# A change to a kernel

A Trainium2 kernel in Tile. Each change is traced through the code before it is run; then its result is given, and at the end why.

## The kernel

This version passes the check below.

~~~python
from contextlib import ExitStack
import numpy as np
import concourse.bass as bass
import concourse.tile as tile
from concourse import mybir
from concourse.masks import make_identity
from concourse._compat import with_exitstack
F32 = mybir.dt.float32
AF = mybir.ActivationFunctionType
ALU = mybir.AluOpType
AX = mybir.AxisListType
P = 128
S = 56
C = 128
WS = 7
SS = 3
SE = S + SS
NH = 4
HD = C // NH
WT = WS * WS
NWR = S // WS
RT = WS * S
NT = S * S
NM = 32
FF = 512
NF = FF // P
TC = 2 * S
NCH = NT // TC
NG = NT // (8 * S)
GT = 8 * S
NL = 4 * S
JP = 64
HB = 512
HALVES = (slice(0, P // 2), slice(P // 2, P))
SQRT_S = float(np.sqrt(float(S)))
QS = HD ** (-0.5)
FF_GROUPS = (3 * P,) * 7 + (7 * JP,)
PW = JP + WT
CONV_BEGIN = NWR // 2 + 1
@with_exitstack
def swin_fourier_kernel(
    ctx: ExitStack,
    tc: tile.TileContext,
    x: bass.AP,
    rpb_rev: bass.AP,
    w_qkv_t: bass.AP,
    w_proj_t: bass.AP,
    b_proj: bass.AP,
    w0: bass.AP,
    w1: bass.AP,
    W1: bass.AP,
    b1: bass.AP,
    W2: bass.AP,
    b2: bass.AP,
    shift_mask: bass.AP,
    group_avg: bass.AP,
    dct: bass.AP,
    idct_w: bass.AP,
    idct_h: bass.AP,
    out: bass.AP,
):
    nc = tc.nc
    NB = x.shape[0]
    const = ctx.enter_context(tc.tile_pool(name="const", bufs=1))
    big = ctx.enter_context(tc.tile_pool(name="big", bufs=1))
    work = ctx.enter_context(tc.tile_pool(name="work", bufs=2))
    small = ctx.enter_context(tc.tile_pool(name="small", bufs=4))
    psum = ctx.enter_context(tc.tile_pool(name="psum", bufs=2, space=bass.MemoryType.PSUM))
    dram = ctx.enter_context(tc.tile_pool(name="dram", bufs=2, space=bass.MemoryType.DRAM))
    def bank(tag, bufs):
        return psum.tile([P, HB], F32, tag=tag, name=tag, bufs=bufs)
    def attn_bank():
        return bank("pa", 4)
    def conv_bank():
        return bank("pc", 4)
    def chunks_of(t, b, n0, n1):
        tok = t[b].rearrange("h w c -> (h w) c")
        wrap = (S - SS) // 2
        if n0 < wrap:
            e = min(n1, wrap)
            part = tok[SS * S + n0 * TC : SS * S + e * TC].rearrange("(n p) c -> p n c", p=TC)
            yield n0, e, slice(0, TC), part
        if n0 <= wrap < n1:
            yield wrap, wrap + 1, slice(0, S), t[b, S - 1].unsqueeze(1)
            yield wrap, wrap + 1, slice(S, TC), t[b, 0].unsqueeze(1)
        if n1 > wrap + 1:
            a = max(n0, wrap + 1)
            t0 = (2 * a + SS) % S * S
            part = tok[t0 : t0 + (n1 - a) * TC].rearrange("(n p) c -> p n c", p=TC)
            yield a, n1, slice(0, TC), part
    def load_image(b):
        t = big.tile([TC, NCH, C], F32, tag="xl", name="xl", bufs=2)
        h = NCH // 2
        for n0, n1 in ((0, h), (h, NCH)):
            for a, e, p, src in chunks_of(x, b, n0, n1):
                nc.sync.dma_start(t[p, a:e], src)
        return t
    xls = {0: load_image(0)}
    FIRST = ("gavg", "wqkv", "bproj")
    def const_load(shape, src, name):
        t = const.tile(shape, F32, tag=name, name=name)
        (nc.scalar if name in FIRST else nc.sync).dma_start(t, src)
        return t
    ident = const.tile([P, P], F32, tag="ident", name="ident")
    make_identity(nc, ident)
    ident_x = const.tile([TC, 2, SE], F32, tag="ident_x", name="ident_x")
    for r in range(2):
        nc.vector.tensor_copy(ident_x[:, r, :S], ident[:TC, r * S : (r + 1) * S])
        nc.vector.tensor_copy(ident_x[:, r, S:], ident[:TC, r * S : r * S + SS])
    gavg = const_load([P, P], group_avg, "gavg")
    wqkv = const_load([P, 3 * C], w_qkv_t, "wqkv")
    wproj = const_load([P, C], w_proj_t, "wproj")
    bproj = const_load([TC, C], b_proj.partition_broadcast(TC), "bproj")
    rpb = work.tile([P, 4, C], F32, tag="zT", name="rpb", bufs=4).rearrange("p n c -> p (n c)")
    rpb = rpb[:, : NH * WT].rearrange("p (h y x) -> p h y x", h=NH, y=WS)
    nc.vector.memset(rpb, 0.0)
    span = 2 * WS - 1
    with nc.allow_non_contiguous_dma(reason="relative position bias, once"):
        cols = work.tile([P, 4, C], F32, tag="zT", name="rpb_cols", bufs=4).rearrange("p n c -> p (n c)")
        cols = cols[:WS, : NH * span * WS].rearrange("p (h y x) -> p h y x", h=NH, y=span)
        for ix in range(WS):
            src = bass.AP(
                rpb_rev.tensor, rpb_rev.offset + WS - 1 - ix, [[span, NH * span], [1, WS]]
            )
            (nc.scalar if ix % 2 else nc.sync).dma_start(
                cols[ix : ix + 1].rearrange("p h y x -> p (h y) x"), src.unsqueeze(0)
            )
        for iy in range(WS):
            nc.sync.dma_start(
                rpb[iy * WS : (iy + 1) * WS], cols[:, :, WS - 1 - iy : span - iy]
            )
    nc.sync.dma_start(rpb[JP : JP + WT], rpb[0:WT])
    mask_sb = const.tile([P, 2, 2, WT], F32, tag="mask", name="mask")
    nc.vector.memset(mask_sb, 0.0)
    for hh in range(2):
        rows = slice(hh * JP, hh * JP + WT)
        for k, src in enumerate((shift_mask[:, 0, 0:WT], shift_mask[:, 2, JP : JP + WT])):
            nc.sync.dma_start(mask_sb[rows, :, k], src.rearrange("r p j -> p r j"))
    NP = NWR // 2
    bm = const.tile([P, 2, 2, NP, 2, WT], F32, tag="bm", name="bm")
    nc.gpsimd.memset(bm, 0.0)
    rpb_f = rpb.rearrange("p (t u) y x -> p t u (y x)", u=2)
    for r in range(2):
        for t in range(2):
            for half in range(2):
                rows = slice(half * JP, half * JP + WT)
                for k, p0, p1 in ((0, 0, NP - half), (1, NP - half, NP)):
                    for p in range(p0, p1):
                        nc.vector.tensor_tensor(
                            bm[rows, r, t, p],
                            rpb_f[rows, t],
                            mask_sb[rows, r, k].unsqueeze(1).to_broadcast([WT, 2, WT]),
                            ALU.add,
                        )
    dct_w = const_load([TC, 2 * NM], dct, "dct_w")
    dct_h = const.tile([TC, 2 * NM], F32, tag="dct_h", name="dct_h")
    for r in range(0, TC, S):
        nc.sync.dma_start(dct_h[r : r + S - SS], dct[r + SS : r + S])
        nc.sync.dma_start(dct_h[r + S - SS : r + S], dct[r : r + SS])
    idctw = const.tile([P, 2 * S], F32, tag="idctw", name="idctw")
    idcth = const.tile([P, S, 2], F32, tag="idcth", name="idcth")
    with nc.allow_non_contiguous_dma(reason="constant, once"):
        for blk in range(8):
            li = blk // 4
            ls = slice(blk * NM // 2, (blk + 1) * NM // 2)
            modes = slice(blk // 2 * NM + blk % 2, (blk // 2 + 1) * NM, 2)
            nc.sync.dma_start(idctw[ls], idct_w[modes, li * 2 * S : (li + 1) * 2 * S])
            src = idct_h.rearrange("p (h r) -> p h r", r=4)[modes, :, 2 * li : 2 * li + 2]
            nc.sync.dma_start(idcth[ls, : S - SS], src[:, SS:])
            nc.sync.dma_start(idcth[ls, S - SS :], src[:, :SS])
    idcth = idcth.rearrange("p h r -> p (h r)")
    w1sb = const_load([P, NM, C], w1, "w1sb")
    w0sb = const_load([P, NM, C], w0, "w0sb")
    wff1 = const_load([P, FF], W1, "wff1")
    b1sb = const_load([P, NF], b1.rearrange("(f p) -> p f", p=P), "b1sb")
    wff2 = const_load([P, NF, C], W2.rearrange("(f p) o -> p f o", p=P), "wff2")
    b2sb = const_load([P, C], b2.partition_broadcast(P), "b2sb")
    mhalf = const.tile([P, 1], F32, tag="mhalf", name="mhalf")
    nc.gpsimd.memset(mhalf, -0.5)
    gmean = const.tile([TC, P], F32, tag="gmean", name="gmean")
    nc.gpsimd.memset(gmean, 1.0 / (4 * NT))
    k_sb = [big.tile([P, 2, NWR, WT], F32, tag=f"k{i}", name=f"k{i}") for i in range(2)]
    heads = const.tile([P, 2], F32, tag="heads", name="heads")
    nc.vector.memset(heads, 0.0)
    for h in range(NH):
        nc.vector.memset(heads[h * HD : (h + 1) * HD, h % 2 : h % 2 + 1], 1.0)
    q_sb, v_sb, a_sb = [], [], []
    for i in range(2):
        q_sb.append(big.tile([P, RT + JP - WT], F32, tag=f"q{i}", name=f"q{i}"))
        nc.gpsimd.memset(q_sb[i], 0.0)
    for i in range(3):
        v_sb.append(big.tile([P, NWR // 2, C], F32, tag=f"v{i}", name=f"v{i}"))
    for i in range(2):
        a_sb.append(big.tile([P, NH, NP, JP], F32, tag=f"a{i}", name=f"a{i}"))
        nc.gpsimd.memset(a_sb[i], 0.0)
    class Image:
        pass
    def image_begin(b):
        im = Image()
        im.b = b
        im.x = xls.pop(b) if b in xls else load_image(b)
        im.xw, im.aT = {}, {}
        im.st = small.tile([P, NWR, 6], F32, tag="st0", name="st0", bufs=2)
        im.part = small.tile([TC, 2, C // 4, NWR], F32, tag="part", name="part", bufs=1)
        im.scr = dram.tile([S, S, C], F32, tag="scr", name="scr", bufs=3)
        return im
    def image_group(im, i):
        pt = attn_bank()
        pt4 = pt[:, : 8 * S].rearrange("p (j r s) -> p j r s", r=8, s=WS)
        for c in range(4):
            nc.tensor.transpose(
                pt4[:, :, 2 * c : 2 * c + 2],
                im.x[:, WS * i // 2 + c],
                ident_x[:, :, SS:].rearrange("p r (j s) -> p j r s", s=WS),
            )
        mine = pt4[:, :, i % 2 : i % 2 + WS].rearrange("p j r s -> p j (r s)")
        im.xw[i] = big.tile([P, RT + JP - WT], F32, tag="xw", name="xw", bufs=10)
        nc.gpsimd.memset(im.xw[i][:, RT:], 0.0)
        xw = im.xw[i][:, :RT]
        nc.scalar.copy(xw.rearrange("p (j t) -> p j t", t=WT), mine)
        nc.vector.bn_stats(im.st[:, i], xw)
        n0, n1 = WS * i // 2, WS * (i + 1) // 2
        piece = im.x[:, n0:n1]
        nc.gpsimd.tensor_tensor(
            piece, piece, bproj.unsqueeze(1).to_broadcast([TC, n1 - n0, C]), ALU.add
        )
    def image_norm(im):
        mv = small.tile([P, 2], F32, tag="mv", name="mv")
        nc.vector.bn_aggr(mv, im.st)
        yield
        pg = attn_bank()
        nc.tensor.matmul(pg[:, 0:1], lhsT=gavg, rhs=mv[:, 0:1], start=True, stop=True)
        gm = small.tile([P, 1], F32, tag="gm", name="gm")
        nc.vector.tensor_copy(gm, pg[:, 0:1])
        nc.vector.tensor_scalar(im.xw[0][:, RT : RT + 1], gm, -1.0, None, ALU.mult)
        d = small.tile([P, 1], F32, tag="d", name="d")
        nc.vector.tensor_tensor(d, mv[:, 0:1], gm, ALU.subtract)
        e = small.tile([P, 1], F32, tag="e", name="e")
        nc.vector.scalar_tensor_tensor(
            out=e, in0=d, scalar=d, in1=mv[:, 1:2], op0=ALU.mult, op1=ALU.add
        )
        yield
        pv = attn_bank()
        nc.tensor.matmul(pv[:, 0:1], lhsT=gavg, rhs=e, start=True, stop=True)
        ve = small.tile([P, 1], F32, tag="ve", name="ve")
        nc.vector.tensor_scalar(ve, pv[:, 0:1], 1e-5, None, ALU.add)
        rstd = small.tile([P, 1], F32, tag="rstd0", name="rstd0")
        nc.gpsimd.tensor_tensor(rstd, ve, mhalf, ALU.pow)
        nb = small.tile([P, 1], F32, tag="nb0", name="nb0")
        nc.vector.scalar_tensor_tensor(
            out=nb, in0=gm, scalar=-1.0, in1=rstd, op0=ALU.mult, op1=ALU.mult
        )
        im.w = work.tile([P, 3 * C], F32, tag="wn", name="wn")
        yield
        nc.scalar.mul(im.w, wqkv, rstd)
        pb = attn_bank()
        nc.tensor.matmul(pb[:, 0:1], lhsT=wqkv[:, 2 * C :], rhs=nb, start=True, stop=True)
        im.bias = small.tile([P, 5], F32, tag="bqkv", name="bqkv")
        nc.vector.tensor_copy(im.bias[:, 2:3], pb[:, 0:1])
        yield
    def attn_qk(im, i, r, first):
        n = RT if i else RT + 1
        q, k, src = q_sb[r % 2], k_sb[r % 2], im.xw[i][:, :n]
        pq = attn_bank()
        nc.tensor.matmul(pq[:, :n], lhsT=im.w[:, 0:C], rhs=src, start=True, stop=True)
        if i == 0:
            nc.scalar.mul(im.bias[:, 0:1], pq[:, RT:n], QS)
        nc.scalar.activation(
            q[:, :RT], pq[:, :RT], AF.Identity, bias=im.bias[:, 0:1], scale=QS
        )
        pk = attn_bank()
        nc.tensor.matmul(pk[:, :n], lhsT=im.w[:, C : 2 * C], rhs=src, start=True, stop=True)
        if i == 0:
            for u in range(2):
                nc.scalar.mul(im.bias[:, 3 + u : 4 + u], pk[:, RT:n], heads[:, u : u + 1])
        pk3 = pk[:, :RT].rearrange("p (w j) -> p w j", j=WT)
        nc.scalar.activation(
            k[:, 0], pk3, AF.Identity, bias=im.bias[:, 3:4], scale=heads[:, 0:1]
        )
        if first:
            nc.scalar.activation(
                k[:, 1], pk3, AF.Identity, bias=im.bias[:, 4:5], scale=heads[:, 1:2]
            )
        else:
            nc.vector.tensor_scalar(
                k[:, 1], pk3, heads[:, 1:2], im.bias[:, 4:5], ALU.mult, ALU.add
            )
    def attn_v(im, i, r):
        pv = attn_bank()
        for w in (0, 2, 1, 3, 4, 6, 5, 7):
            hs = HALVES[w // 2 % 2]
            j = w // 4 * 2 + w % 2
            nc.tensor.matmul(
                pv[hs, j * C : (j + 1) * C],
                lhsT=im.xw[i][:, w * WT : w * WT + JP],
                rhs=im.w[:, 2 * C : 3 * C],
                start=True,
                stop=True,
            )
        nc.scalar.copy(v_sb[r % 3].rearrange("j p c -> j (p c)"), pv)
    def attn_scores(im, i, r):
        q, k, a = q_sb[r % 2], k_sb[r % 2], a_sb[r % 2]
        ps = [attn_bank(), attn_bank()]
        for pr in range(NP):
            for hp in range(2):
                cs = HALVES[hp]
                for e in range(2):
                    w = 2 * pr + e
                    nc.tensor.matmul(
                        ps[hp][HALVES[e], pr * 2 * WT : (pr + 1) * 2 * WT],
                        lhsT=q[cs, w * WT : w * WT + JP],
                        rhs=k[cs, :, w],
                        start=True,
                        stop=True,
                    )
        for hp in range(2):
            nc.vector.tensor_tensor(
                a[:, 2 * hp : 2 * hp + 2, :, 0:WT].rearrange("p u w j -> p w u j"),
                ps[hp][:, :RT].rearrange("p (w u j) -> p w u j", u=2, j=WT),
                bm[:, i // (NWR - 1), hp],
                ALU.add,
            )
    def attn_max(r):
        a3 = a_sb[r % 2].rearrange("p t w j -> p (t w) j")[:, :, 0:WT]
        mx = small.tile([P, 2 * NWR], F32, tag="mx", name="mx")
        nc.vector.tensor_reduce(mx, a3, axis=AX.X, op=ALU.max)
        nc.gpsimd.tensor_tensor(
            a3, a3, mx.unsqueeze(2).to_broadcast([P, 2 * NWR, WT]), ALU.subtract
        )
    def attn_exp(r):
        a3 = a_sb[r % 2].rearrange("p t w j -> p (t w) j")[:, :, 0:WT]
        nc.scalar.activation(a3, a3, AF.Exp)
    def attn_divide(r):
        a3 = a_sb[r % 2].rearrange("p t w j -> p (t w) j")[:, :, 0:WT]
        sm = small.tile([P, 2 * NWR], F32, tag="sm", name="sm")
        nc.vector.tensor_reduce(sm, a3, axis=AX.X, op=ALU.add)
        rs = small.tile([P, 2 * NWR], F32, tag="rs", name="rs")
        nc.vector.reciprocal(rs, sm)
        nc.gpsimd.tensor_tensor(
            a3, a3, rs.unsqueeze(2).to_broadcast([P, 2 * NWR, WT]), ALU.mult
        )
    def attn_transpose(im, i, r):
        a = a_sb[r % 2]
        im.aT[i] = []
        for hf in range(2):
            pt = attn_bank()
            for h in range(NH):
                nc.tensor.transpose(
                    pt[:PW, h * P : h * P + PW],
                    a[:PW, h, 2 * hf : 2 * hf + 2].rearrange("p w j -> p (w j)")[:, :PW],
                    ident[:PW, :PW],
                )
            aT = work.tile([P, 4, P], F32, tag="aT", name="aT", bufs=4)
            src = pt[:PW].rearrange("p (m x) -> p m x", x=P)[:, :, :PW]
            if hf:
                nc.scalar.copy(aT[:PW, :, :PW], src)
            else:
                nc.vector.tensor_copy(aT[:PW, :, :PW], src)
            im.aT[i].append(aT)
    def attn_values(im, i, r):
        v = v_sb[r % 3]
        po = [attn_bank(), attn_bank()]
        HALF = RT // 2
        po4 = [p[:, :HALF].rearrange("p (r n s) -> p n r s", r=WS, s=WS) for p in po]
        for f in range(2):
            for e in range(2):
                for h in range(NH):
                    for u in range(2):
                        ks = slice(u * JP, u * JP + WT)
                        nc.tensor.matmul(
                            po4[u][h * HD : (h + 1) * HD, 2 * f + e],
                            lhsT=v[ks, 2 * f + e, h * HD : (h + 1) * HD],
                            rhs=im.aT[i][f][ks, h, e * JP : e * JP + WT],
                            start=True,
                            stop=True,
                        )
        if i % 2 == 0:
            im.oT = work.tile([P, 2 * RT], F32, tag="oT", name="oT", bufs=1)
        oT = im.oT
        oTr = oT[:, i % 2 * RT : (i % 2 + 1) * RT].rearrange("p (r x) -> p r x", x=S)
        for u in range(2):
            src = po[u][:, :HALF].rearrange("p (r f x) -> p r f x", r=WS, f=2)
            x0 = SS + u * 2 * WS
            if not u:
                dst = bass.AP(
                    oTr.tensor, oTr[:, :, x0:].offset, [oTr.ap[0], [S, WS], [4 * WS, 2], [1, 2 * WS]]
                )
                parts = [(dst, src)]
            else:
                n = S - 4 * WS - x0
                parts = [
                    (oTr[:, :, x0 : x0 + 2 * WS], src[:, :, 0]),
                    (oTr[:, :, S - n : S], src[:, :, 1, :n]),
                    (oTr[:, :, 0:SS], src[:, :, 1, n:]),
                ]
            for d, f in parts:
                if u:
                    nc.vector.tensor_scalar(d, f, im.bias[:, 2:3], None, ALU.add)
                else:
                    nc.scalar.activation(d, f, AF.Identity, bias=im.bias[:, 2:3])
    def attn_project(im, i):
        oT = im.oT
        n0, n1 = WS * i // 2, WS * (i + 1) // 2
        base = i // 2 * WS
        pp = attn_bank()
        for n in range(n0, n1):
            nc.tensor.matmul(
                pp[:TC, (n - n0) * C : (n - n0 + 1) * C],
                lhsT=oT[:, (n - base) * TC : (n - base + 1) * TC],
                rhs=wproj,
                start=True,
                stop=True,
            )
        piece = im.x[:, n0:n1]
        nc.vector.tensor_tensor(
            piece,
            pp[:TC, : (n1 - n0) * C].rearrange("p (n c) -> p n c", c=C),
            piece,
            ALU.add,
        )
        nc.sync.dma_start(
            im.scr[2 * n0 : 2 * n1].rearrange("(n r) w c -> (r w) n c", r=2), piece
        )
    def attn_sums(im, i):
        n0, n1 = WS * i // 2, WS * (i + 1) // 2
        piece = im.x[:, n0:n1]
        nc.vector.tensor_reduce(
            im.part[:, 0, :, i],
            piece.rearrange("p n (g c) -> p g n c", c=4),
            axis=AX.XY,
            op=ALU.add,
        )
        yield
        sq = work.tile([TC, 4, C], F32, tag="z", name="sq", bufs=3)[:, : n1 - n0]
        nc.scalar.activation(sq, piece, AF.Square)
        nc.vector.tensor_reduce(
            im.part[:, 1, :, i],
            sq.rearrange("p n (g c) -> p g n c", c=4),
            axis=AX.XY,
            op=ALU.add,
        )
        yield
    def fourier_stats(im):
        tot = small.tile([TC, 2, C // 4], F32, tag="tot", name="tot")
        nc.vector.tensor_reduce(
            tot.rearrange("p k g -> p (k g)"),
            im.part.rearrange("p k g i -> p (k g) i"),
            axis=AX.X,
            op=ALU.add,
        )
        yield
        pg = attn_bank()
        nc.tensor.matmul(
            pg[:, : C // 2],
            lhsT=gmean,
            rhs=tot.rearrange("p k g -> p (k g)"),
            start=True,
            stop=True,
        )
        own = small.tile([P, 2, C // 4], F32, tag="own", name="own", bufs=1)
        nc.vector.scalar_tensor_tensor(
            out=own,
            in0=pg[:, : C // 2].rearrange("p (k g) -> p k g", k=2),
            scalar=4.0,
            in1=gavg.rearrange("p (g c) -> p g c", c=4)[:, :, 0]
            .unsqueeze(1)
            .to_broadcast([P, 2, C // 4]),
            op0=ALU.mult,
            op1=ALU.mult,
        )
        ms = small.tile([P, 2], F32, tag="ms", name="ms")
        nc.vector.tensor_reduce(ms, own, axis=AX.X, op=ALU.add)
        nm2 = small.tile([P, 1], F32, tag="nm2", name="nm2")
        nc.vector.scalar_tensor_tensor(
            out=nm2, in0=ms[:, 0:1], scalar=-1.0, in1=ms[:, 0:1], op0=ALU.mult, op1=ALU.mult
        )
        ve = small.tile([P, 1], F32, tag="ve1", name="ve1")
        nc.vector.scalar_tensor_tensor(
            out=ve, in0=nm2, scalar=1e-5, in1=ms[:, 1:2], op0=ALU.add, op1=ALU.add
        )
        rstd = small.tile([P, 1], F32, tag="rstd1", name="rstd1")
        nc.gpsimd.tensor_tensor(rstd, ve, mhalf, ALU.pow)
        shift = small.tile([P, 1], F32, tag="shift", name="shift")
        nc.vector.scalar_tensor_tensor(
            out=shift, in0=ms[:, 0:1], scalar=-SQRT_S, in1=rstd, op0=ALU.mult, op1=ALU.mult
        )
        im.rstd, im.shift = rstd, shift
        im.zT, im.zscr = {}, {}
        yield
    CH = 7
    def transform(im, width, g):
        if g == 0:
            y = big.tile([P, NM * S + JP - S], F32, tag="y", name="y", bufs=2)
            nc.gpsimd.memset(y[:, NM * S :], 0.0)
            if width:
                im.yw = y
            else:
                im.yh = y
        y = im.yw if width else im.yh
        if width:
            tok = im.x[:, CH * g : CH * (g + 1)]
        else:
            tok = im.cols.pop(g)
        dct_sb = dct_w if width else dct_h
        py = conv_bank()
        for c in range(CH):
            for hs in HALVES:
                nc.tensor.matmul(
                    py[hs, c * 2 * NM : (c + 1) * 2 * NM],
                    lhsT=tok[:, c, hs],
                    rhs=dct_sb,
                    start=True,
                    stop=True,
                )
        y = y[:, : NM * S].rearrange("p (k s) -> p k s", s=S)
        nc.scalar.mul(
            y[:, :, 2 * CH * g : 2 * CH * (g + 1)].rearrange("p k (n r) -> p k n r", r=2),
            py[:, : 2 * CH * NM].rearrange("p (n k r) -> p k n r", k=NM, r=2),
            im.rstd,
        )
        if g == NCH // CH - 1:
            nc.scalar.activation(y[:, 0], y[:, 0], AF.Identity, bias=im.shift)
    def load_columns(im, g):
        t = work.tile([TC, CH, C], F32, tag="htok", name="htok", bufs=2)
        src = im.scr.rearrange("h (n r) c -> r h n c", r=2)
        for r in range(2):
            nc.sync.dma_start(t[r * S : (r + 1) * S], src[r, :, CH * g : CH * (g + 1)])
        im.cols[g] = t
    def mix(im, width, g):
        y, wmix = (im.yw, w0sb) if width else (im.yh, w1sb)
        if g == 0:
            im.zscr[width] = dram.tile([S, 2, NM // 2, C], F32, tag="zscr", name="zscr", bufs=3)
        pz = conv_bank()
        for c in range(4):
            for u in range(2):
                k = 8 * g + 2 * c + u
                nc.tensor.matmul(
                    pz[u * JP : (u + 1) * JP, c * C : (c + 1) * C],
                    lhsT=y[:, k * S : k * S + JP],
                    rhs=wmix[:, k],
                    start=True,
                    stop=True,
                )
        z = work.tile([P, 4, C], F32, tag="z", name="z", bufs=3)
        nc.scalar.copy(z.rearrange("p k c -> p (k c)"), pz)
        for u in range(2):
            nc.sync.dma_start(
                im.zscr[width][:, u, 4 * g : 4 * g + 4], z[u * JP : u * JP + S]
            )
    LINES = [(l, min(16, S - l)) for l in range(0, S, 16)]
    def load_modes(im, width, g):
        l0, n = LINES[g]
        zT = work.tile([P, 4, C], F32, tag="zT", name="zT", bufs=4)
        nc.sync.dma_start(
            zT[:, : n // 4],
            im.zscr[width][l0 : l0 + n].rearrange("(m r) u k c -> (r u k) m c", r=4),
        )
        im.zT[width, g] = zT
    def modes_back(im, width, g):
        if width and g == 0:
            im.xf = big.tile([P, S, S], F32, tag="xf", name="xf", bufs=2)
        zT = im.zT.pop((width, g))
        idct = idctw if width else idcth
        l0, n = LINES[g]
        nch = n // 4
        px = [conv_bank(), conv_bank()]
        for c in range(nch):
            for li, ls in enumerate(HALVES):
                for hs in HALVES:
                    nc.tensor.matmul(
                        px[li][hs, c * 2 * S : (c + 1) * 2 * S],
                        lhsT=zT[ls, c, hs],
                        rhs=idct[ls, :],
                        start=True,
                        stop=True,
                    )
        for li in range(2):
            src = px[li][:, : nch * 2 * S]
            if width:
                dst = im.xf[:, l0 : l0 + n].rearrange("p (c l r) w -> p l c (r w)", l=2, r=2)
                (nc.vector.tensor_copy if li else nc.scalar.copy)(
                    dst[:, li], src.rearrange("p (c m) -> p c m", c=nch)
                )
            else:
                dst = im.xf[:, :, l0 : l0 + n].rearrange("p h (c l r) -> p l c h r", l=2, r=2)
                nc.vector.tensor_tensor(
                    dst[:, li],
                    src.rearrange("p (c h r) -> p c h r", c=nch, r=2),
                    dst[:, li],
                    ALU.add,
                )
    def ff_in(im, g):
        t0, n = sum(FF_GROUPS[:g]), FF_GROUPS[g]
        k, last = n // P, n % P
        xff = im.xf.rearrange("p r w -> p (r w)")
        scr_tok = im.scr.rearrange("h w c -> (h w) c")
        res = work.tile([P, 4, C], F32, tag="res", name="res")
        nc.sync.dma_start(
            res[:, :k], scr_tok[t0 : t0 + k * P].rearrange("(n p) c -> p n c", p=P)
        )
        if last:
            nc.sync.dma_start(res[:last, k], scr_tok[t0 + k * P : t0 + n])
        for c0, c1, m in ((0, k, P), (k, k + 1, last)):
            if m:
                nc.gpsimd.tensor_tensor(
                    res[:m, c0:c1],
                    res[:m, c0:c1],
                    b2sb[:m].unsqueeze(1).to_broadcast([m, c1 - c0, C]),
                    ALU.add,
                )
        im.res = res
        im.hid = []
        for f in range(NF):
            ph = conv_bank()
            nc.tensor.matmul(
                ph[:, :n],
                lhsT=wff1[:, f * P : (f + 1) * P],
                rhs=xff[:, t0 : t0 + n],
                start=True,
                stop=True,
            )
            hf = work.tile([P, max(FF_GROUPS)], F32, tag="hid", name="hid", bufs=NF)
            nc.scalar.activation(hf[:, :n], ph[:, :n], AF.Relu, bias=b1sb[:, f : f + 1])
            im.hid.append(hf)
    def ff_out(im, g):
        t0, n = sum(FF_GROUPS[:g]), FF_GROUPS[g]
        k, last = n // P, n % P
        res = im.res
        out_tok = out[im.b].rearrange("h w c -> (h w) c")
        chunks = [P] * k + ([last] if last else [])
        pf = conv_bank()
        for c, m in enumerate(chunks):
            for f in range(NF):
                nc.tensor.matmul(
                    pf[:m, c * C : (c + 1) * C],
                    lhsT=im.hid[f][:, c * P : c * P + m],
                    rhs=wff2[:, f],
                    start=(f == 0),
                    stop=(f == NF - 1),
                )
        for c0, c1, m in ((0, k, P), (k, k + 1, last)):
            if m:
                nc.vector.tensor_tensor(
                    res[:m, c0:c1],
                    pf[:m, c0 * C : c1 * C].rearrange("p (n c) -> p n c", c=C),
                    res[:m, c0:c1],
                    ALU.add,
                )
        c = 0
        while c < len(chunks):
            m = chunks[c]
            o = t0 + c * P + SS * S
            if o < NT < o + m:
                nc.sync.dma_start(out_tok[o:NT], res[: NT - o, c])
                nc.sync.dma_start(out_tok[: o + m - NT], res[NT - o : m, c])
                c += 1
                continue
            e = c + 1
            while e < len(chunks) and chunks[e] == m and (o >= NT or o + (e + 1 - c) * m <= NT):
                e += 1
            o %= NT
            nc.sync.dma_start(
                out_tok[o : o + (e - c) * m].rearrange("(n p) c -> p n c", p=m), res[:m, c:e]
            )
            c = e
    images = {}
    STEPS = NWR // 2
    FF_BEGIN = 4
    def row(r):
        return (images[r // NWR], r % NWR) if 0 <= r < NB * NWR else (None, 0)
    def rows(g):
        return [(*row(r), r) for r in (2 * g, 2 * g + 1) if row(r)[0]]
    def fourier(g):
        b, d = divmod(g - CONV_BEGIN, STEPS)
        return [(images[b - k], d + k * STEPS) for k in (1, 0) if 0 <= b - k < NB]
    first_done = set()
    def once(what, r):
        return (what, r) not in first_done
    def step(g):
        prev, cur, b, i = rows(g - 1), rows(g), *divmod(g, STEPS)
        conv = fourier(g)
        following = images.get(b + 1)
        def groups(js):
            if following:
                for j in js:
                    image_group(following, j)
        norm = None
        if following and i == STEPS - 1:
            norm = image_norm(following)
        if i == STEPS - 1:
            groups((6, 7))
        if norm:
            next(norm)
        for im, d in conv:
            if d >= FF_BEGIN:
                ff_in(im, 2 * (d - FF_BEGIN))
        for im, j, r in prev:
            if once("divide", r):
                attn_divide(r)
        sums = []
        for im, j, r in rows(g - 2):
            if once("sums", r):
                sums.append(attn_sums(im, j))
                next(sums[-1])
        for im, j, r in cur:
            attn_qk(im, j, r, False)
        if norm:
            next(norm)
        for k in sums:
            next(k)
        for im, d in conv:
            if d == 0:
                im.stats = fourier_stats(im)
                im.cols = {}
                next(im.stats)
                load_columns(im, 0)
                load_columns(im, 1)
            if d in (2, 3):
                for k in range(len(LINES)):
                    load_modes(im, d == 2, k)
        for im, d in conv:
            if d >= FF_BEGIN:
                ff_out(im, 2 * (d - FF_BEGIN))
                ff_in(im, 2 * (d - FF_BEGIN) + 1)
        for im, d in conv:
            if d == 0:
                next(im.stats)
        if norm:
            next(norm)
        if i == STEPS - 2:
            groups((0, 1, 2))
        for im, j, r in prev:
            attn_transpose(im, j, r)
        for im, j, r in prev[:1]:
            attn_values(im, j, r)
        for k in range(2):
            for im, d in conv:
                if d in (2, 3):
                    modes_back(im, d == 2, k)
        for im, j, r in cur:
            attn_scores(im, j, r)
        for k in range(2, 4):
            for im, d in conv:
                if d in (2, 3):
                    modes_back(im, d == 2, k)
        for im, j, r in cur:
            attn_max(r)
        for im, d in conv:
            if d == 0:
                for k in range(4):
                    transform(im, True, k)
            if d in (0, 1):
                for k in (2 * d, 2 * d + 1):
                    transform(im, False, k)
                    if d == 0:
                        load_columns(im, k + 2)
            if d in (1, 2):
                for k in range(4):
                    mix(im, d == 1, k)
        for im, j, r in cur:
            attn_v(im, j, r)
        for im, j, r in prev[1:]:
            attn_values(im, j, r)
        for im, j, r in cur:
            attn_exp(r)
        for im, d in conv:
            if d >= FF_BEGIN:
                ff_out(im, 2 * (d - FF_BEGIN) + 1)
        for im, j, r in prev:
            attn_project(im, j)
        if i == 1 and b + 1 < NB:
            images[b + 1] = image_begin(b + 1)
        if i == STEPS - 2:
            groups((3, 4, 5))
        if norm:
            next(norm)
    def next_image(cycle):
        b, i = divmod(cycle, NWR)
        if b + 1 < NB:
            if i == 2:
                images[b + 1] = image_begin(b + 1)
            for j in {4: (0, 1), 5: (2, 3, 4), 6: (5, 6, 7)}.get(i, ()):
                image_group(images[b + 1], j)
    def first_rows(cycle, norm):
        im, i = row(cycle)
        attn_qk(im, i, cycle, True)
        if cycle:
            attn_exp(cycle - 1)
        next(norm)
        last, j = row(cycle - 3)
        if last:
            attn_project(last, j)
        im2, i2 = row(cycle - 2)
        if im2:
            attn_transpose(im2, i2, cycle - 2)
        if cycle:
            attn_divide(cycle - 1)
            first_done.add(("divide", cycle - 1))
        attn_scores(im, i, cycle)
        attn_max(cycle)
        if im2:
            attn_values(im2, i2, cycle - 2)
        if last:
            for _ in attn_sums(last, j):
                pass
            first_done.add(("sums", cycle - 3))
        attn_v(im, i, cycle)
        next(norm)
        next_image(cycle)
        if cycle == NWR - 1:
            attn_exp(cycle)
            attn_project(im2, i2)
        next(norm)
    def nothing():
        while True:
            yield
    ET = mybir.EngineType
    with tc.manual_schedule(engines={ET.PE, ET.Activation, ET.DVE, ET.Pool}):
        images[0] = image_begin(0)
        for i in range(NWR):
            image_group(images[0], i)
        for _ in image_norm(images[0]):
            pass
        norm = nothing()
        for cycle in range(NWR):
            first_rows(cycle, norm)
            norm = nothing()
            if cycle == NWR - 2 and NB > 1:
                norm = image_norm(images[1])
                next(norm)
        for g in range(STEPS, NB * STEPS + CONV_BEGIN + FF_BEGIN + len(FF_GROUPS) // 2 - STEPS):
            step(g)
def _constants():
    inner, edge = np.zeros(WS, np.int64), (np.arange(WS) >= WS - SS).astype(np.int64)
    mask = np.zeros((2, 3, P, WT), np.float32)
    for r, rows in enumerate((inner, edge)):
        for s in range(3):
            for half in range(2):
                cols = edge if (s == 2 and half == 1) else inner
                region = (2 * rows[:, None] + cols[None, :]).reshape(-1)
                m = np.where(region[:, None] != region[None, :], -100.0, 0.0)
                mask[r, s, half * JP : half * JP + WT] = m
    gavg = np.kron(np.eye(C // 4), np.full((4, 4), 0.25)).astype(np.float32)
    n = np.arange(S)
    d = np.cos(np.pi * (n[None, :] + 0.5) * np.arange(NM)[:, None] / S) * np.sqrt(2.0 / S)
    d[0] = np.sqrt(1.0 / S)
    two, four = np.eye(2), np.eye(4)
    dct = np.einsum("rq,kw->rwkq", two, d).reshape(TC, 2 * NM)
    idct_w = np.einsum("rq,kw->rkqw", four, d).reshape(4 * NM, NL)
    idct_h = np.einsum("rq,kh->rkhq", four, d).reshape(4 * NM, NL)
    out = {"shift_mask": mask, "group_avg": gavg, "dct": dct}
    out |= {"idct_w": idct_w, "idct_h": idct_h}
    return {k: np.ascontiguousarray(v, dtype=np.float32) for k, v in out.items()}
def kernel(**inputs):
    import concourse.bacc as _bacc
    from concourse.bass_utils import run_bass_kernel_spmd as _run
    x = np.asarray(inputs["x"])
    given = {
        "x": x,
        "rpb_rev": np.asarray(inputs["L0_conv_rpb_table"])[::-1].T,
        "w_qkv_t": np.asarray(inputs["L0_conv_w_qkv"]).T,
        "w_proj_t": np.asarray(inputs["L0_conv_w_proj"]).T,
        "b_proj": inputs["L0_conv_b_proj"],
        "w0": np.asarray(inputs["L1_conv_w0"]).transpose(0, 2, 1),
        "w1": np.asarray(inputs["L1_conv_w1"]).transpose(0, 2, 1),
        "W1": inputs["L1_conv_W1"],
        "b1": inputs["L1_conv_b1"],
        "W2": inputs["L1_conv_W2"],
        "b2": inputs["L1_conv_b2"],
    }
    given |= _constants()
    nc = _bacc.Bacc("TRN2", target_bir_lowering=False, num_devices=1)
    arrays, args = {}, []
    for name, a in given.items():
        a = np.ascontiguousarray(a)
        arrays[f"in_{name}_dram"] = a
        args.append(
            nc.dram_tensor(
                f"in_{name}_dram", a.shape, mybir.dt.from_np(a.dtype), kind="ExternalInput"
            ).ap()
        )
    args.append(nc.dram_tensor("out_0_dram", x.shape, F32, kind="ExternalOutput").ap())
    with tile.TileContext(nc) as tc:
        swin_fourier_kernel(tc, *args)
    r = _run(nc, [arrays], core_ids=[0])
    return r.results[0]["out_0_dram"]
~~~

## The check

Each version is built for the chip and then run in the instruction-level simulator with its race detector on. The run must end, and the outputs must be finite and agree with the reference within bounds. A version can fail by a data race, a semaphore race, a deadlock, NaN or inf, wrong values, a read of memory that it has not written, or a refusal by the build. The simulator fills memory that was never written with NaN and refuses most reads of bytes that still belong to an earlier tile. Tile gives a tile its slot at its first write; tiles of one tag take their slots in the order in which the code first writes them, while other ready work may be reordered; a deadlock over slots is found when the kernel is built.

## Change 1, to the kernel above

~~~diff
--- before.py
+++ after.py
@@ -665,14 +665,17 @@
             c = e
     images = {}
     STEPS = NWR // 2
-    FF_BEGIN = 4
+    FF_BEGIN = 6
     def row(r):
         return (images[r // NWR], r % NWR) if 0 <= r < NB * NWR else (None, 0)
     def rows(g):
         return [(*row(r), r) for r in (2 * g, 2 * g + 1) if row(r)[0]]
     def fourier(g):
         b, d = divmod(g - CONV_BEGIN, STEPS)
-        return [(images[b - k], d + k * STEPS) for k in (1, 0) if 0 <= b - k < NB]
+        return [(images[b - k], d + k * STEPS)
+            for k in (2, 1, 0)
+            if 0 <= b - k < NB and d + k * STEPS < FF_BEGIN + len(FF_GROUPS) // 2
+        ]
     first_done = set()
     def once(what, r):
         return (what, r) not in first_done
@@ -706,24 +709,23 @@
             attn_qk(im, j, r, False)
         if norm:
             next(norm)
+        for im, d in conv:
+            if d == 0:
+                im.cols = {}
+                load_columns(im, 0)
+                load_columns(im, 1)
+            if 2 <= d < FF_BEGIN:
+                for k in range(2):
+                    load_modes(im, d < 4, d % 2 * 2 + k)
+        for im, d in conv:
+            if d >= FF_BEGIN:
+                ff_out(im, 2 * (d - FF_BEGIN))
+                ff_in(im, 2 * (d - FF_BEGIN) + 1)
         for k in sums:
             next(k)
         for im, d in conv:
             if d == 0:
                 im.stats = fourier_stats(im)
-                im.cols = {}
-                next(im.stats)
-                load_columns(im, 0)
-                load_columns(im, 1)
-            if d in (2, 3):
-                for k in range(len(LINES)):
-                    load_modes(im, d == 2, k)
-        for im, d in conv:
-            if d >= FF_BEGIN:
-                ff_out(im, 2 * (d - FF_BEGIN))
-                ff_in(im, 2 * (d - FF_BEGIN) + 1)
-        for im, d in conv:
-            if d == 0:
                 next(im.stats)
         if norm:
             next(norm)
@@ -731,18 +733,19 @@
             groups((0, 1, 2))
         for im, j, r in prev:
             attn_transpose(im, j, r)
+        for im, d in conv:
+            if d == 0:
+                next(im.stats)
+        def back(k):
+            for im, d in conv:
+                if 2 <= d < FF_BEGIN:
+                    modes_back(im, d < 4, d % 2 * 2 + k)
+        back(0)
+        for im, j, r in cur:
+            attn_scores(im, j, r)
+        back(1)
         for im, j, r in prev[:1]:
             attn_values(im, j, r)
-        for k in range(2):
-            for im, d in conv:
-                if d in (2, 3):
-                    modes_back(im, d == 2, k)
-        for im, j, r in cur:
-            attn_scores(im, j, r)
-        for k in range(2, 4):
-            for im, d in conv:
-                if d in (2, 3):
-                    modes_back(im, d == 2, k)
         for im, j, r in cur:
             attn_max(r)
         for im, d in conv:
~~~

### Trace

**Step 1. The hunks.**
- `FF_BEGIN = 4` becomes 6. This shifts every `ff_in`/`ff_out` (tags `res`, `hid`, `pc`) and the last value of the outer `range`.
- `fourier` adds `k=2` and the bound `d + k*STEPS < FF_BEGIN + len(FF_GROUPS)//2`, which is 6+4 = 10.
- `im.cols`, `load_columns`, `load_modes` and the middle `ff_out`/`ff_in` move ahead of the second `next(k)` of the sums. `load_modes` now takes two groups per step over d=2..5 (tags `zT`, `zscr`).
- The first `next(im.stats)` stays after the sums. The second goes after `attn_transpose` (one `pa` bank).
- `back(0)` and `back(1)` replace the four-group loops. `attn_values(prev[:1])` moves after `attn_scores(cur)` and `back(1)`.

**Step 2. Range and image indices.** STEPS=4 and CONV_BEGIN=5. The range ends at 4NB+5+6+4-4 = 4NB+11, exclusive.
- Image NB-1 has d=0 at g=4NB+1 and d=9 at g=4NB+10, which is the last trip, so ff groups 6 and 7 are emitted.
- First trip, g=4: `divmod(-1,4)` = (-1,3). `0 <= b-k` fails for every k, so the list is empty.
- g=5: image 0 with d=0. g=13: b=2, d=0, giving image 0 at d=8, image 1 at d=4, image 2 at d=0. g=15: d=2 gives candidates 10, 6, 2, and 10 is filtered out.

Each image therefore sees d=0..9 exactly once. `images[b]` is created at step 4(b-1)+1 or earlier, long before 4b+5.

**Step 3. Does every mode group run, in the right order?** `load_modes(im, d < 4, d % 2 * 2 + k)` gives d=2: width 0,1; d=3: width 2,3; d=4: height 0,1; d=5: height 2,3. LINES has four entries (0, 16, 32, 48 with n=8), so all are covered. `modes_back` uses the same formula, so each `im.zT.pop((width, g))` finds its key from the same step. `im.xf` is created at `width and g == 0`, which is d=2, k=0. The height add reads `dst` across all rows of xf. Its first use is d=4, after width groups 2 and 3 in d=3, so no row is read before its write. `mix` fills width zscr at d=1 and height zscr at d=2, both before the reads at d=2 and d=4.

**Step 4. Stats order.** At step 4b+5, `rows(g-2)` holds the last two rows of image b. Their second `next(k)` still precedes `fourier_stats`, so `part` has all eight columns when `tot` reduces it. `im.rstd`, `im.shift`, `im.zT` and `im.zscr` are set by the second `next`, before `transform(im, True, k)`. `im.cols = {}` now precedes `load_columns` in its own block. The columns read `im.scr`, whose last write is in `attn_project` of step 4b+4, earlier in the code. `part` (bufs=1) is rewritten by image b+1 from step 4b+6, after `tot` at 4b+5. Nothing is left unset.

**Step 5. Moved attention work.** Does `attn_values(prev[:1])` now meet overwritten data? It reads `v_sb[r % 3]` with r=2g-2. The writer that collides is `attn_v` of 2g+1, still later in the step. It reads `im.aT`, four `aT` slots from two transposed rows, which no later call of this step rewrites. `attn_scores(cur)` writes `a_sb`, already consumed by `attn_transpose` above it. `oT` (bufs=1) is first written here, after the previous step's `attn_project`. The order survives.

**Step 6. PSUM tags.** `pa` has 4 banks and `pc` 4, eight in total. The stats matmul bank is evacuated by the next DVE instruction. Scores take two banks per row, followed at once by the DVE adds. `modes_back` takes two `pc` banks and evacuates both before returning. No bank is held across a generator yield, so the fixed orders of PE, ACT, DVE and Pool contain no wait on a later instruction. The Trainium skill's PSUM page calls for keeping two engines off one bank; separate tiles and Tile's dependencies do that, and the flags of the matmuls are unchanged.

**Step 7. Lifetimes on SBUF tags and on the DRAM tag `zscr`.** `xf` (bufs=2): image b lives from step 4b+7 to the `ff_in` at d=9, step 4b+14. Image b+2 first writes at 4b+15, so it just fits. `zT` (4): only one of the concurrent d values lies in 2..5, so two tiles per step. `hid` and `res`: only one image is in 6..9 at a time, and the in/out/in/out order is kept. `y` is used at d=0..2 as before. `zscr` (3): W(b) 4b+6 to 4b+8, H(b) 4b+7 to 4b+10, W(b+1) from 4b+10, H(b+1) at 4b+11. All fit.

**Step 8. The DRAM tag `scr`, bufs=3.** Image b is now read until step 4b+14 (`ff_in` groups 6 and 7). Image b+3 first writes at `attn_project` of step 4(b+3)+1 = 4b+13, so for NB of 4 or more the write precedes the old tile's last reads in code order. NB is `x.shape[0]` and is not printed. Is this a cycle? The write is `nc.sync.dma_start(im.scr[...], piece)`, and the `manual_schedule` set is PE, Activation, DVE and Pool. SP is absent, so if the write had to wait, its ready DMAs may pass the waiting one.

The remaining reads are the `res` loads of groups 6 and 7. Their slots come from groups 4 and 5, and both of those finish with `ff_out` in step 4b+13, before `attn_project`. So the loads need nothing that follows the write, even if the next DVE write to `im.x` had to wait for it. Once they land, `scr` of image b is released, and the write could go if it had waited for that. Even a wait there would be a delay, not a loop.

**Step 9. Would such a delay spread?** `xl` of image b+3 would be held by the delayed DMA, but its slot is next wanted by image b+5, loaded at step 4b+17. `load_columns` of image b+3 comes at step 4b+17 as well. Neither feeds the reads of groups 6 and 7. No tile shape grew, so space is unchanged, and no new operand or engine appears.

**Step 10. Weighing.** No value, order or lifetime fault was found. The riskiest new access is the first `scr` write of image b+3, one step before image b's last read. `manual_schedule(engines={ET.PE, ET.Activation, ET.DVE, ET.Pool})`, which leaves SP free, together with the early release of `res`, would close it even if that write had to wait. The remaining doubt is a slot deadlock there. The forecast is a pass.

Verdict before the run: it passes the check (chance of passing: 83 in 100).

### Result

The version passed the check.

## Why change 1 passed

A near version produced NaN or inf:

~~~text
output 0 (32, 56, 56, 128): relative error nan (under 2e-2 is asked for); farthest at (0, 0, 0, 0): nan for -1.4507943391799927; 6553600 of 12845056 elements are not finite
~~~

From that version to this one:

~~~diff
--- before.py
+++ after.py
@@ -673,5 +673,8 @@
     def fourier(g):
         b, d = divmod(g - CONV_BEGIN, STEPS)
-        return [(images[b - k], d + k * STEPS) for k in (1, 0) if 0 <= b - k < NB]
+        return [(images[b - k], d + k * STEPS)
+            for k in (2, 1, 0)
+            if 0 <= b - k < NB and d + k * STEPS < FF_BEGIN + len(FF_GROUPS) // 2
+        ]
     first_done = set()
     def once(what, r):
~~~

The place most easily broken is the reach of `fourier`. With `FF_BEGIN = 6` and eight entries in `FF_GROUPS`, feed-forward runs at d = 6..9, but `for k in (1, 0)` with STEPS 4 reaches only d = 7. `for k in (2, 1, 0)` adds d = 8 and 9. The bound `d + k * STEPS < FF_BEGIN + len(FF_GROUPS) // 2` stops at 10, where `FF_GROUPS[8]` would be out of range.

The near version lacks exactly that. It runs groups 0 to 3, which is 4 × 384 = 1536 tokens of 3136. The other 1600 tokens × 128 channels × 32 images are 6,553,600 elements, the message's count exactly. Output tokens are offset by `SS * S` = 168, so the written ones are 168 to 1703. Token 0 is stored by the last group's wrap, which explains the nan at (0, 0, 0, 0).

The deciding rule comes from the code: every output token must be stored by some `ff_out`. The check supplies the NaN for memory never written. The old `FF_BEGIN = 4` protected `(1, 0)`, since d then ended at 7.

The later readers of `xf` also fit its two buffers: `xf` of image b ends at step 4b+14, and image b+2 first writes at 4b+15.

On a chip. No chip run of this version is shown, and a pass in the simulator leaves that open.

The trace in hindsight. The forecast was right. Step 2 decided it: it counted the range end as 4NB+11 and found that each image "sees d=0..9 exactly once", the property that the near version loses. Step 8 rested partly on a guess about the builder, that SP DMAs "may pass the waiting one". The pass settles that the `scr` tiles give no deadlock in the build, with NB = 32 by the message's shape; it does not show by which order the DMAs were issued.

To carry over. When a change lengthens a software pipeline by moving a stage's start, list every stage number each image visits, check that the overlap window (here the values of `k`) reaches the last one, and count the output tokens stored.
